# A change to a kernel

A Trainium2 kernel in Tile. Each change is traced through the code before it is run; then its result is given, and at the end why.

## The inputs

From the reference program:

~~~python
kernel_name = 'mk_conv_seq_d2_conv_nchw192_8c7def'
~~~

The reference program's inputs, by name, type and shape:

~~~text
x: float32 [16, 192, 56, 56]
L0_conv_norm1_g: float32 [192]
L0_conv_norm1_b: float32 [192]
L0_conv_qkv_w: float32 [192, 576]
L0_conv_qkv_b: float32 [576]
L0_conv_proj_w: float32 [192, 192]
L0_conv_proj_b: float32 [192]
L0_conv_rel_bias: float32 [169, 6]
L0_conv_norm2_g: float32 [192]
L0_conv_norm2_b: float32 [192]
L0_conv_fc1_w: float32 [192, 768]
L0_conv_fc1_b: float32 [768]
L0_conv_fc2_w: float32 [768, 192]
L0_conv_fc2_b: float32 [192]
L1_conv_w1: float32 [48, 192]
L1_conv_gamma: float32 [48]
L1_conv_beta: float32 [48]
L1_conv_running_mean: float32 [48]
L1_conv_running_var: float32 [48]
L1_conv_w2: float32 [1728, 48]
L1_conv_b2: float32 [1728]
L1_conv_bias: float32 [192]
~~~

## The kernel

This version passes the check below. Parts that the changes do not touch are left out, as marked.

~~~python
from contextlib import ExitStack
import concourse.bass as bass
import concourse.tile as tile
from concourse import mybir
from concourse.masks import make_identity
from concourse._compat import with_exitstack
F32 = mybir.dt.float32
AF = mybir.ActivationFunctionType
ALU = mybir.AluOpType
AX = mybir.AxisListType
DIM, HEADS, HD = 192, 6, 32
C0, C1 = 128, 64
IMG = 56
NTOK = IMG * IMG
WS, SHIFT = 7, 3
NWIN = IMG // WS
N = WS * WS
T = WS * IMG
PW = 64 + N
HALF = IMG // 2
STEPS = NWIN // 2
HID = 4 * DIM
NFC = HID // 128
RED = DIM // 4
NTAP = 4
SCALE = HD ** -0.5
EPS = 1e-5
MASKED = -3.0e38
LAST = IMG - SHIFT
PR = 14
# ... lines 31 to 58 left out
):
    nc = tc.nc
    B = x.shape[0]
    NS = B * STEPS
    ctx.enter_context(nc.allow_non_contiguous_dma(reason="parameters, once"))
    const = ctx.enter_context(tc.tile_pool(name="const", bufs=1))
    xpool = ctx.enter_context(tc.tile_pool(name="xpool", bufs=3))
    work = ctx.enter_context(tc.tile_pool(name="work", bufs=2))
    one = ctx.enter_context(tc.tile_pool(name="one", bufs=1))
    small = ctx.enter_context(tc.tile_pool(name="small", bufs=4))
    psum = ctx.enter_context(tc.tile_pool(name="psum", bufs=1, space=bass.MemoryType.PSUM))
    def bank(name, k):
        return psum.tile([128, 512], F32, tag=f"bank{k}", name=name)
    def banks(name, k):
# ... lines 73 to 271 stand in the diff
        const.tile([128, 2 * HEADS, 64], F32, tag=f"prob{i}", name=f"prob{i}") for i in range(4)
# ... lines 273 to 280 stand in the diff
        return (
            x0[:, 1:, :].rearrange("p (h r) c -> p h r c", h=2)[:, :, s : s + WS, :],
            x1[:, 1 + s : 1 + s + WS, :],
        )
    def flat_of(i):
# ... lines 286 to 292 stand in the diff
        v0, v1 = flat_of(i)
        s0 = one.tile([128, 2, T], F32, tag=f"sq0{side}", name=f"sq0_{key}")
        s1 = one.tile([128, T], F32, tag=f"sq1{side}", name=f"sq1_{key}")
        if engine is nc.scalar:
            nc.scalar.activation(s0, v0, AF.Square)
            nc.scalar.activation(s1, v1, AF.Square)
        else:
            engine.tensor_tensor(s0, v0, v0, ALU.mult)
            engine.tensor_tensor(s1, v1, v1, ALU.mult)
        sqs[key] = s0, s1
    def norm_stats(key, i, side):
        v0, v1 = flat_of(i)
        s0, s1 = sqs.pop(key)
        st = bank(f"st_{key}", side)
# ... lines 307 to 311 left out
                    mm(st[p : p + 32, :T], lhs, rhs, k == 0, k == 1)
        stats[side] = st
    def norm_devs(keys):
        sides = sorted(keys)
        d = one.tile([128, T], F32, tag="dev", name=f"dev_{keys[sides[0]]}")
        mean = {s: slice(s * 64, s * 64 + 64) for s in sides}
        var = {s: slice(64 - s * 64, 128 - s * 64) for s in sides}
        for s in sides:
            nc.scalar.activation(d[var[s]], stats[s][mean[s], :T], AF.Square)
        for s in sides:
            nc.vector.tensor_tensor(d[var[s]], stats[s][var[s], :T], d[var[s]], ALU.subtract)
        p = slice(0, 128) if len(sides) == 2 else var[sides[0]]
        nc.scalar.activation(d[p], d[p], AF.Sqrt, bias=eps_t[p])
        table(AF.Gelu)
# ... lines 326 to 332 stand in the diff
            v = one.tile([128, 2, T], F32, tag=tag, name=f"dv_{keys[side]}")
# ... lines 334 to 343 stand in the diff
        w1_ = win1[:, :, 0:N].rearrange("p w (r c) -> p r w c", c=WS)
        cut = WS - SHIFT
        for ws, cs, at, n in (
            (slice(0, NWIN - 1), slice(0, WS), SHIFT, NWIN - 1),
            (slice(NWIN - 1, NWIN), slice(0, cut), IMG - cut, 1),
            (slice(NWIN - 1, NWIN), slice(cut, WS), 0, 1),
        ):
            m = n * (cs.stop - cs.start)
# ... lines 352 to 358 stand in the diff
                    ALU.mult,
# ... lines 360 to 366 stand in the diff
                    ALU.mult,
                )
    def norm2_scale(i, dv):
        v0, v1 = flat_of(i)
        y0 = one.tile([128, 2, T], F32, tag="yn0", name=f"yn0_{i}")
        y1 = one.tile([128, T], F32, tag="yn1", name=f"yn1_{i}")
        nc.gpsimd.tensor_tensor(y0, v0, dv, ALU.mult)
        for h in range(2):
            p = slice(h * 64, h * 64 + 64)
            nc.gpsimd.tensor_tensor(y1[p], v1[p], dv[p, h], ALU.mult)
        return y0, y1
    def long(dst, w, cols, r0, start):
        for h in range(2):
            mm(dst[h], w[:, 0, cols], r0[h], start, not start)
# ... lines 381 to 384 left out
    def attention_qk(i):
        r0 = [win0[:, h, :, 0:N] for h in range(2)]
        r1 = win1[:, :, 0:N]
        q4 = one.tile([128, 2, T], F32, tag="q4", name=f"q4_{i}")
        q2 = one.tile([128, T], F32, tag="q2", name=f"q2_{i}")
# ... lines 390 to 398 left out
        pk, pq, pe = ps
# ... lines 400 to 409 left out
        for a in range(2):
# ... lines 411 to 413 left out
            for h in range(2):
                p = slice(64 + h * HD, 64 + (h + 1) * HD)
                g = a * 2 + h
                nc.scalar.activation(
# ... lines 418 to 420 left out
                    bias=qkb[p, 2:3],
                )
        return q4, q2
    def attention_v(i):
        pvs = [banks(f"pv_{i}_{blk}", k) for blk, k in ((0, 2), (1, 0))]
        def at(blk, e, h):
# ... lines 427 to 443 left out
        whole(1, False)
        return pvs
    def attention_v_out(pvs):
        for blk, pv in enumerate(pvs):
            src = pv.rearrange("p h (w n) -> p h w n", w=2)[:, :, :, 0:DIM]
            src = src.rearrange("p h w (g j d) -> p h w g j d", j=2, d=HD)
            for s in range(2):
                for j in range(2):
                    for h in range(2):
                        dst = vbd[j * 64 : j * 64 + N, h].rearrange(
                            "p (b w s) g (j d) -> p b w s g j d", b=2, s=2, j=2
                        )[:, blk, :, s, :, j, :]
                        f = src[s * 64 : s * 64 + N, h, :, :, j, :]
                        if j == 0:
# ... lines 458 to 464 stand in the diff
            sc = banks(f"sc_{i}_{wp}", (1, 2, 0, 1)[wp])
            for g in range(3):
                for r in range(2):
                    p = slice(r * 64, r * 64 + 64)
                    for s in range(2):
                        w = wp * 2 + s
                        m = 64 - s * (64 - N)
                        cols = slice(w * N, w * N + m)
                        mm(
                            sc[s * 64 : s * 64 + m, r, g * 2 * N : (g + 1) * 2 * N],
                            q4[p, g, cols] if g < 2 else q2[p, cols],
                            kbd[p, g, w].rearrange("p h t -> p (h t)"),
                            True,
                            True,
# ... lines 479 to 481 left out
            nc.vector.tensor_tensor(e, sc[:PW, :, : HEADS * N], rel, ALU.add)
            es.append(e)
            ehs.append(e.rearrange("p a (h k) -> p (a h) k", k=N))
        def top(wp):
            t = small.tile([PW, 2 * HEADS, 1], F32, tag="top", name=f"top_{i}_{wp}")
            nc.vector.tensor_reduce(t, ehs[wp], AX.X, ALU.max)
            nc.vector.tensor_tensor(
                ehs[wp], ehs[wp], t.broadcast_to([PW, 2 * HEADS, N]), ALU.subtract
            )
            nc.scalar.activation(es[wp], es[wp], AF.Exp)
        def share(wp):
            t = small.tile([PW, 2 * HEADS, 1], F32, tag="tot", name=f"tot_{i}_{wp}")
            nc.vector.tensor_reduce(t, ehs[wp], AX.X, ALU.add)
            nc.vector.reciprocal(t, t)
# ... lines 496 to 512 stand in the diff
            for g in range(3):
                h = a * HEADS + 2 * g
                nc.tensor.transpose(
                    pt[:, a, g * PW : (g + 1) * PW],
                    prob[wp][:PW, h : h + 2, :].rearrange("p h k -> p (h k)"),
                    ident[:PW, :PW],
                )
        prt = one.tile([128, 2, 3 * PW], F32, tag="prt", name=f"prt_{i}_{wp}", bufs=4)
        nc.scalar.copy(prt, pt[:, :, : 3 * PW])
        return prt
    def attention_weigh(po, po1, wp, prt):
        for s in range(2):
            w = wp * 2 + s
            for a, g in ((0, 0), (0, 1), (1, 0), (1, 1), (0, 2), (1, 2)):
                r, k = (g, a) if g < 2 else (a, 2)
                o = po[:, a] if g < 2 else po1
                at = (g if g < 2 else a) * 64
# ... lines 530 to 536 left out
    def attention_values(i, prts):
        po, po1 = banks(f"po_{i}", 0), bank(f"po1_{i}", 1)
        for wp in range(4):
            attention_weigh(po, po1, wp, prts[wp])
        o = one.tile([128, 3, WS, NWIN, WS], F32, tag="o", name=f"o_{i}")
        for k, src in enumerate((po[:, 0], po[:, 1], po1)):
            nc.scalar.copy(
                o[:, k].rearrange("p r w c -> p w r c"),
                src[:, :T].rearrange("p (w r c) -> p w r c", r=WS, c=WS),
            )
        return o.rearrange("p k r w c -> p k (r w c)")
    def project(i, o):
        pp1, pp = bank(f"pp1_{i}", 0), banks(f"pp_{i}", 1)
        for a in range(2):
            mm(pp1[a * 64 : a * 64 + 64, :T], wp0[:, C0:DIM], o[:, a], True, False)
        mm(pp1[:, :T], wp2, o[:, 2], False, True)
        for a in range(2):
            mm(pp[:, a, :T], wp0[:, 0:C0], o[:, a], True, False)
        for a in range(2):
            p = slice(a * 64, a * 64 + 64)
            mm(pp[:, a, :T], wp1[p], o[p, 2], False, True)
        v0, v1 = rows_of(i)
        q1 = pp1[:, :T].rearrange("p (r c) -> p r c", c=IMG)
        q0 = pp[:, :, :T].rearrange("p h (r c) -> p h r c", c=IMG)
# ... lines 561 to 571 stand in the diff
        def cols(f):
            return slice(f * 128, (f + 1) * 128)
        def take(f):
            phs[f] = banks(f"ph_{i}_{f}", (1, 2, 0)[f % 3])
            dsts[f] = [phs[f][:, h, :T] for h in range(2)]
        def gelu(f):
            nc.scalar.activation(hid[:, f], phs[f][:, :, :T], AF.Gelu, bias=f1b[:, f : f + 1])
        for f in range(3):
            take(f)
            long(dsts[f], wf1, cols(f), y0, True)
        for f in range(3):
            short(dsts[f], wf1, cols(f), y1, False)
            gelu(f)
# ... lines 585 to 591 left out
    def mlp_second(i, hid, turn):
        pf1, pf = bank(f"pf1_{i}", 0), banks(f"pf_{i}", 2)
        for f in range(NFC):
            for a in range(2):
                mm(
                    pf1[a * 64 : a * 64 + 64, :T],
                    wf2[:, f, C0:DIM],
                    hid[:, f, a],
                    f == 0,
                    f == NFC - 1,
                )
        for f in range(NFC):
            for a in range(2):
                mm(pf[:, a, :T], wf2[:, f, 0:C0], hid[:, f, a], f == 0, f == NFC - 1)
            if f >= 2:
                turn(f - 2)
        return pf1, pf
    sums = {}
    def mlp_out(i, pf1, pf):
        b, s = divmod(i, STEPS)
        if s == 0:
# ... lines 613 to 622 stand in the diff
        nc.vector.tensor_reduce(pooled, sums.pop(b), AX.X, ALU.add)
        x0, x1 = images[b]
        nc.gpsimd.tensor_copy(x0[:, 0, :], x0[:, IMG, :])
# ... lines 626 to 648 stand in the diff
        y = work.tile([128, PR, IMG], F32, tag="y", name=f"y_{b}_{n}", bufs=3)
        nc.scalar.activation(
# ... lines 651 to 663 stand in the diff
                dst, src, wt[:, kc, t : t + 1], dst, ALU.mult, ALU.add
            )
        tap(0, y[:, :, 1:], up[:, :, : IMG - 1])
        tap(2, y[:, :, : IMG - 1], up[:, :, 1:])
# ... lines 668 to 674 stand in the diff
        if kc:
            halves = [(slice(h * 64, h * 64 + 64), slice(C0, DIM), lo + h * HALF) for h in range(2)]
        for p, c, at in halves:
            k = min(PR, LAST - at)
# ... lines 679 to 686 stand in the diff
        ready = []
        while k and convs and "wt" in convs[0]:
            c = convs[0]
            ready.append((c["b"], c["wt"], c["n"]))
            c["n"] += 1
            k -= 1
# ... lines 693 to 700 stand in the diff
            norm_stats(keys[0], i + 2, 0)
# ... lines 702 to 727 stand in the diff
        table(AF.Sqrt)
        ys = [(*c, conv_begin(*c)) for c in conv_ready(2)]
        prts = []
# ... lines 731 to 741 stand in the diff
            norm_squares(f"1_{i + 3}", i + 3, 0, nc.gpsimd)
        o = attention_values(i, prts) if has(i) else None
        for c in ys:
# ... lines 745 to 762 stand in the diff
    "x",
    "L0_conv_norm1_g",
    "L0_conv_norm1_b",
    "L0_conv_qkv_w",
    "L0_conv_qkv_b",
    "L0_conv_proj_w",
    "L0_conv_proj_b",
    "L0_conv_rel_bias",
    "L0_conv_norm2_g",
    "L0_conv_norm2_b",
    "L0_conv_fc1_w",
    "L0_conv_fc1_b",
    "L0_conv_fc2_w",
# ... lines 776 to 786 left out
def _window_masks():
    import numpy as np
    late = np.arange(WS) >= WS - SHIFT
    ys, xs = np.repeat(late, WS), np.tile(late, WS)
    m = np.zeros((PW, 2, 2, N), np.float32)
    for s in range(2):
        for row in range(2):
            for pair in range(2):
                cut = np.zeros((N, N), bool)
# ... lines 796 to 824 left out
~~~

## The check

Each version is built for the chip and then run in the instruction-level simulator with its race detector on. The run must end, and the outputs must be finite and agree with the reference within bounds. A version can fail by a data race, a semaphore race, a deadlock, NaN or inf, wrong values, a read of memory that it has not written, or a refusal by the build. The simulator fills memory that was never written with NaN and refuses most reads of bytes that still belong to an earlier tile. Tile gives a tile its slot at its first write; tiles of one tag take their slots in the order in which the code first writes them, while other ready work may be reordered; a deadlock over slots is found when the kernel is built.

## Change 1, to the kernel above

~~~diff
--- before.py
+++ after.py
@@ -73,199 +73,87 @@
         return psum.tile([128, 2, 512], F32, tag=f"banks{k}", name=name)
     def mm(dst, lhs, rhs, start, stop):
         nc.tensor.matmul(dst, lhs, rhs, start=start, stop=stop, skip_group_check=True)
-    def load_x(b, queue):
+    def new_x(b):
         t0 = xpool.tile([128, IMG + 1, IMG], F32, tag="x0", name=f"x0_{b}")
         t1 = xpool.tile([128, HALF + 1, IMG], F32, tag="x1", name=f"x1_{b}")
+        return t0, t1
+    def load_x(b, queue):
+        t0, t1 = new_x(b)
         queue.dma_start(t0[:, 1 : 1 + LAST], x[b, 0:C0, SHIFT:IMG])
         queue.dma_start(t0[:, 1 + LAST : 1 + IMG], x[b, 0:C0, 0:SHIFT])
         queue.dma_start(t1[0:64, 1 : 1 + HALF], x[b, C0:DIM, SHIFT : SHIFT + HALF])
         queue.dma_start(t1[64:128, 1 : 1 + LAST - HALF], x[b, C0:DIM, SHIFT + HALF : IMG])
         queue.dma_start(t1[64:128, 1 + LAST - HALF : 1 + HALF], x[b, C0:DIM, 0:SHIFT])
         return t0, t1
-    images = {0: load_x(0, nc.sync)}
-    ident = const.tile([128, 128], F32, tag="ident", name="ident")
-    make_identity(nc, ident)
-    eps_t = const.tile([128, 1], F32, tag="eps", name="eps_t")
-    nc.vector.memset(eps_t, EPS)
-    sel = const.tile([128, 3, 32], F32, tag="sel", name="sel")
-    nc.vector.memset(sel, 0.0)
-    nc.vector.memset(sel[:, 0], 1.0 / DIM)
-    nc.vector.memset(sel[0:64, 1], 1.0 / DIM)
-    nc.vector.memset(sel[64:128, 2], 1.0 / DIM)
-    ones = one.tile([128, 128], F32, tag="e", name="ones", bufs=4)
-    nc.vector.memset(ones, 1.0 / DIM)
-    def column(src, lo, name, n=128):
-        t = const.tile([n, 1], F32, tag=name, name=name)
-        nc.scalar.dma_start(t, src[lo : lo + n].rearrange("(p o) -> p o", o=1))
-        return t
-    def column2(src, name):
-        t = const.tile([128, 1], F32, tag=name, name=name)
+    def load_rows(t0, t1, b, lo, hi, queue):
         for h in range(2):
-            nc.scalar.dma_start(
-                t[h * 64 : h * 64 + 64], src[C0:DIM].rearrange("(p o) -> p o", o=1)
-            )
-        return t
-    def rows2(dst, src):
+            base = h * HALF
+            for a, e, off in (
+                (base + lo, min(base + hi, LAST), SHIFT),
+                (max(base + lo, LAST), base + hi, -LAST),
+            ):
+                if a < e:
+                    queue.dma_start(t0[:, 1 + a : 1 + e], x[b, 0:C0, a + off : e + off])
+                    queue.dma_start(
+                        t1[h * 64 : h * 64 + 64, 1 + a - base : 1 + e - base],
+                        x[b, C0:DIM, a + off : e + off],
+                    )
+    images = {}
+    def rows2(dst, src, queue):
         for h in range(2):
-            nc.scalar.dma_start(dst[h * 64 : h * 64 + 64], src[C0:DIM])
-    g10, g11 = column(norm1_g, 0, "g10"), column2(norm1_g, "g11")
-    be10, be11 = column(norm1_b, 0, "be10"), column2(norm1_b, "be11")
-    g20, g21 = column(norm2_g, 0, "g20"), column2(norm2_g, "g21")
-    be20, be21 = column(norm2_b, 0, "be20"), column2(norm2_b, "be21")
-    f2b0, f2b1 = column(fc2_b, 0, "f2b0"), column2(fc2_b, "f2b1")
-    pb0, pb1 = column(proj_b, 0, "pb0"), column2(proj_b, "pb1")
-    cb0, cb1 = column(conv_bias, 0, "cb0"), column2(conv_bias, "cb1")
-    def fold(raw0, raw1, g0, g1, dst0, dst1, n, name):
-        nc.vector.tensor_scalar(dst0, raw0, g0, None, ALU.mult)
-        nc.vector.tensor_scalar(dst1, raw1, g1, None, ALU.mult)
+            queue.dma_start(dst[h * 64 : h * 64 + 64], src[C0:DIM])
+    def columns(sources, tag, name, queue, k):
+        n = sum(count for _, count in sources)
+        rows = one.tile([n, 256], F32, tag=tag, name=f"{name}_rows")
+        at = 0
+        for src, count in sources:
+            queue.dma_start(rows[at : at + count, 0:DIM], src.rearrange("(r c) -> r c", c=DIM))
+            at += count
+        nc.vector.tensor_copy(rows[:, DIM:256], rows[:, C0:DIM])
+        pt = bank(f"{name}_p", k)
+        for c in range(2):
+            nc.tensor.transpose(
+                pt[:, c * n : (c + 1) * n], rows[:, c * 128 : (c + 1) * 128], ident[:n, :n]
+            )
+        cols = const.tile([128, 2, n], F32, tag=name, name=name)
+        nc.vector.tensor_copy(cols.rearrange("p c n -> p (c n)"), pt[:, 0 : 2 * n])
+        return [(cols[:, 0, r : r + 1], cols[:, 1, r : r + 1]) for r in range(n)]
+    def fold_scale(raw, g, dst):
+        for c in range(2):
+            nc.vector.tensor_scalar(dst[:, c], raw[:, c], g[c], None, ALU.mult)
+    def fold_means(dst, n, name, k):
         half = n // 2
-        pm = banks(f"{name}_m", 0)
+        pm = banks(f"{name}_m", k)
         for c in range(2):
             cs = slice(c * half, (c + 1) * half)
-            mm(pm[:, c, :half], ones, dst0[:, cs], True, False)
-            mm(pm[:, c, :half], ones[0:64], dst1[0:64, cs], False, True)
-        for d in (dst0, dst1):
-            dv = d.rearrange("p (c n) -> p c n", c=2)
-            nc.vector.tensor_tensor(dv, dv, pm[:, :, :half], ALU.subtract)
-    def shift(dst, raw0, raw1, lo, n, be0, be1):
-        mm(dst, raw0[:, lo : lo + n], be0, True, False)
-        mm(dst, raw1[0:64, lo : lo + n], be1[0:64], False, True)
-    raw = one.tile([128, 2, 3 * DIM], F32, tag="hid", name="raw")
-    nc.scalar.dma_start(raw[:, 0], qkv_w[0:C0])
-    rows2(raw[:, 1], qkv_w)
-    eff = one.tile([128, 2, 3 * DIM], F32, tag="kbd", name="eff")
-    fold(raw[:, 0], raw[:, 1], g10, g11, eff[:, 0], eff[:, 1], 3 * DIM, "fq")
+            mm(pm[:, c, :half], ones, dst[:, 0, cs], True, False)
+            mm(pm[:, c, :half], ones[0:64], dst[0:64, 1, cs], False, True)
+        return pm
+    def fold_center(dst, n, pm):
+        for c in range(2):
+            dv = dst[:, c].rearrange("p (c n) -> p c n", c=2)
+            nc.vector.tensor_tensor(dv, dv, pm[:, :, : n // 2], ALU.subtract)
+    def shift(dst, raw, lo, n, be):
+        mm(dst, raw[:, 0, lo : lo + n], be[0], True, False)
+        mm(dst, raw[0:64, 1, lo : lo + n], be[1][0:64], False, True)
+    ident = const.tile([128, 128], F32, tag="ident", name="ident")
+    eps_t = const.tile([128, 1], F32, tag="eps", name="eps_t")
+    junk = const.tile([1, 1], F32, tag="junk", name="junk")
+    sel = const.tile([128, 3, 32], F32, tag="sel", name="sel")
+    ones = one.tile([128, 128], F32, tag="e", name="ones", bufs=4)
     wqkv = const.tile([128, 2, 3 * DIM], F32, tag="wqkv", name="wqkv")
-    for to, lo, n, s in (
-        (0, 0, 128, SCALE),
-        (128, DIM, 128, 1.0),
-        (256, 128, 64, SCALE),
-        (320, DIM + 128, 64, 1.0),
-        (384, 2 * DIM, DIM, 1.0),
-    ):
-        nc.vector.tensor_scalar(
-            wqkv[:, :, to : to + n], eff[:, :, lo : lo + n], s, None, ALU.mult
-        )
     qkb = const.tile([128, 3], F32, tag="qkb", name="qkb")
-    for dst, at, lo, n in ((0, 0, 0, 128), (1, 0, DIM, 128), (2, 0, 128, 64), (2, 64, DIM + 128, 64)):
-        nc.scalar.dma_start(
-            qkb[at : at + n, dst : dst + 1], qkv_b[lo : lo + n].rearrange("(p o) -> p o", o=1)
-        )
-    pq = bank("qkb_p", 0)
-    shift(pq[:, 0:1], raw[:, 0], raw[:, 1], 0, 128, be10, be11)
-    shift(pq[:, 1:2], raw[:, 0], raw[:, 1], DIM, 128, be10, be11)
-    shift(pq[0:64, 2:3], raw[:, 0], raw[:, 1], 128, 64, be10, be11)
-    shift(pq[64:128, 2:3], raw[:, 0], raw[:, 1], DIM + 128, 64, be10, be11)
-    nc.vector.tensor_tensor(qkb, qkb, pq[:, 0:3], ALU.add)
-    nc.vector.tensor_scalar(qkb[:, 0:1], qkb[:, 0:1], SCALE, None, ALU.mult)
-    nc.vector.tensor_scalar(qkb[0:64, 2:3], qkb[0:64, 2:3], SCALE, None, ALU.mult)
     wp0 = const.tile([128, DIM], F32, tag="wp0", name="wp0")
-    nc.scalar.dma_start(wp0, proj_w[0:C0])
     wp1 = const.tile([128, C0], F32, tag="wp1", name="wp1")
-    rows2(wp1, proj_w[:, 0:C0])
     wp2 = const.tile([128, 128], F32, tag="wp2", name="wp2")
-    nc.vector.memset(wp2, 0.0)
-    for h in range(2):
-        nc.scalar.dma_start(
-            wp2[h * 64 : h * 64 + 64, h * 64 : h * 64 + 64], proj_w[C0:DIM, C0:DIM]
-        )
-    bv0, bv1 = column(qkv_b, 2 * DIM, "bv0"), column(qkv_b, 2 * DIM + 128, "bv1", 64)
-    pv = bank("bv_p", 1)
-    shift(pv[:, 0:1], raw[:, 0], raw[:, 1], 2 * DIM, 128, be10, be11)
-    shift(pv[0:64, 1:2], raw[:, 0], raw[:, 1], 2 * DIM + 128, 64, be10, be11)
-    nc.vector.tensor_tensor(bv0, bv0, pv[:, 0:1], ALU.add)
-    nc.vector.tensor_tensor(bv1, bv1, pv[0:64, 1:2], ALU.add)
-    pv = bank("pb_p", 0)
-    mm(pv[:, 0:1], wp0[:, 0:C0], bv0, True, False)
-    mm(pv[:, 0:1], wp1[0:64], bv1, False, True)
-    for h in range(2):
-        p = slice(h * 64, h * 64 + 64)
-        mm(pv[p, 1:2], wp0[:, C0:DIM], bv0, True, False)
-        mm(pv[p, 1:2], wp2[0:64, 0:64], bv1, False, True)
-    nc.vector.tensor_tensor(pb0, pb0, pv[:, 0:1], ALU.add)
-    nc.vector.tensor_tensor(pb1, pb1, pv[:, 1:2], ALU.add)
-    rawf = one.tile([128, 2, HID], F32, tag="hid", name="rawf")
-    nc.scalar.dma_start(rawf[:, 0], fc1_w[0:C0])
-    rows2(rawf[:, 1], fc1_w)
     wf1 = const.tile([128, 2, HID], F32, tag="wf1", name="wf1")
-    fold(rawf[:, 0], rawf[:, 1], g20, g21, wf1[:, 0], wf1[:, 1], HID, "ff")
     f1b = const.tile([128, NFC], F32, tag="f1b", name="f1b")
-    nc.scalar.dma_start(f1b, fc1_b.rearrange("(f p) -> p f", p=128))
-    pf = bank("f1b_p", 1)
-    for f in range(NFC):
-        shift(pf[:, f : f + 1], rawf[:, 0], rawf[:, 1], f * 128, 128, be20, be21)
-    nc.vector.tensor_tensor(f1b, f1b, pf[:, :NFC], ALU.add)
     wf2 = const.tile([128, NFC, DIM], F32, tag="wf2", name="wf2")
-    nc.scalar.dma_start(wf2, fc2_w.rearrange("(f p) n -> p f n", p=128))
-    rel_r = work.tile([PW, N, HEADS], F32, tag="y", name="rel_r", bufs=3)
-    nc.vector.memset(rel_r, 0.0)
-    mask_t = one.tile([PW, 2, 2, N], F32, tag="prt", name="mask_t", bufs=4)
-    nc.scalar.dma_start(mask_t, win_mask)
-    side = 2 * WS - 1
-    for j in range(2):
-        for yq in range(WS):
-            q = j * 64 + yq * WS
-            nc.sync.dma_start(
-                rel_r[q : q + WS].rearrange("p (y x) h -> p y (x h)", y=WS),
-                bass.AP(
-                    rel_bias.tensor,
-                    yq * side * HEADS,
-                    [[HEADS, WS], [side * HEADS, WS], [1, WS * HEADS]],
-                ),
-            )
     bias_t = const.tile([PW, 2, 2, 2, HEADS * N], F32, tag="bias_t", name="bias_t")
-    rel_hk = rel_r[:, ::-1, :].rearrange("p k h -> p h k")
-    for r in range(2):
-        for e in range(2):
-            for half in range(2):
-                for g in range(3):
-                    h = 2 * half if g < 2 else 4
-                    row_b = g == 1 or (g == 2 and half == 1)
-                    cut = mask_t[:, int(r and row_b), e, :].rearrange("p (o k) -> p o k", o=1)
-                    nc.vector.tensor_tensor(
-                        bias_t[:, r, e, half].rearrange("p (h k) -> p h k", k=N)[:, 2 * g : 2 * g + 2],
-                        rel_hk[:, h : h + 2],
-                        cut.broadcast_to([PW, 2, N]),
-                        ALU.add,
-                    )
-    w1n = one.tile([RED, 3, 64], F32, tag="prt", name="w1n", bufs=4)
-    nc.scalar.dma_start(w1n, w1.rearrange("r (k c) -> r k c", c=64))
-    w1d = one.tile([RED, 2, 64], F32, tag="prt", name="w1d", bufs=4)
-    for h in range(2):
-        nc.vector.tensor_copy(w1d[:, h], w1n[:, 2])
     w1t = const.tile([128, 2, RED], F32, tag="w1t", name="w1t")
-    pt = bank("w1p", 0)
-    nc.tensor.transpose(
-        pt[:, 0:RED], w1n[:, 0:2].rearrange("r k c -> r (k c)"), ident[:RED, :RED]
-    )
-    nc.tensor.transpose(pt[:, 64 : 64 + RED], w1d.rearrange("r k c -> r (k c)"), ident[:RED, :RED])
-    nc.vector.tensor_copy(
-        w1t, pt[:, 0:128].rearrange("p (k r) -> p k r", k=2)[:, :, 0:RED]
-    )
-    w2n = one.tile([128, 2, NTAP, RED], F32, tag="prt", name="w2n", bufs=4)
-    w2v = w2.rearrange("(c t) r -> c t r", t=9)[:, 0:NTAP, :]
+    w2n = const.tile([128, 2, NTAP, RED], F32, tag="w2n", name="w2n")
     b2t = const.tile([128, 2, NTAP], F32, tag="b2t", name="b2t")
-    b2v = b2.rearrange("(c t) -> c t", t=9)[:, 0:NTAP]
-    nc.scalar.dma_start(w2n[:, 0], w2v[0:C0])
-    nc.scalar.dma_start(b2t[:, 0], b2v[0:C0])
-    rows2(w2n[:, 1], w2v)
-    rows2(b2t[:, 1], b2v)
-    w2t = const.tile([RED, 2, NTAP, 128], F32, tag="w2t", name="w2t")
-    for kc in range(2):
-        pt = bank(f"w2p_{kc}", kc)
-        for t in range(NTAP):
-            nc.tensor.transpose(pt[:RED, t * 128 : (t + 1) * 128], w2n[:, kc, t, :], ident)
-        nc.vector.tensor_copy(w2t[:, kc].rearrange("p t c -> p (t c)"), pt[:RED, :])
-    ga, bt = column(gamma, 0, "ga", RED), column(beta, 0, "bt", RED)
-    rm, rv = column(running_mean, 0, "rm", RED), column(running_var, 0, "rv", RED)
-    bn_s = const.tile([RED, 1], F32, tag="bn_s", name="bn_s")
-    bn_b = const.tile([RED, 1], F32, tag="bn_b", name="bn_b")
-    nc.scalar.activation(bn_s, rv, AF.Sqrt, bias=eps_t[:RED])
-    nc.vector.reciprocal(bn_s, bn_s)
-    nc.vector.tensor_tensor(bn_s, bn_s, ga, ALU.mult)
-    nc.vector.tensor_tensor(bn_b, rm, bn_s, ALU.mult)
-    nc.vector.tensor_tensor(bn_b, bt, bn_b, ALU.subtract)
-    nc.vector.tensor_scalar(bn_s, bn_s, 1.0 / NTOK, None, ALU.mult)
+    bn = const.tile([128, 4, RED], F32, tag="bn", name="bn")
     kbd = one.tile([128, 3, NWIN, 2, N], F32, tag="kbd", name="kbd")
     vbd = const.tile([128, 2, NWIN, HEADS // 2, 64], F32, tag="vbd", name="vbd")
     prob = [
@@ -273,8 +161,11 @@
     ]
     win0 = const.tile([128, 2, NWIN, 64], F32, tag="win0", name="win0")
     win1 = const.tile([128, NWIN, 64], F32, tag="win1", name="win1")
-    for t in [kbd, vbd, win0, win1] + prob:
-        nc.gpsimd.memset(t, 0.0)
+    raw_all = one.tile([128, 2, 6 * DIM + HID], F32, tag="hid", name="raw")
+    raw, eff = raw_all[:, :, 0 : 3 * DIM], raw_all[:, :, 3 * DIM : 6 * DIM]
+    rawf = raw_all[:, :, 6 * DIM :]
+    rel_r = work.tile([PW, N, HEADS], F32, tag="y", name="rel_r", bufs=3)
+    mask_t = one.tile([PW, 2, 2, N], F32, tag="prt", name="mask_t", bufs=4)
     def rows_of(i):
         x0, x1 = images[i // STEPS]
         s = (i % STEPS) * WS
@@ -286,7 +177,6 @@
         v0, v1 = rows_of(i)
         return v0.rearrange("p h r c -> p h (r c)"), v1.rearrange("p r c -> p (r c)")
     sqs, stats = {}, {}
-    junk = const.tile([1, 1], F32, tag="junk", name="junk")
     def table(func):
         nc.scalar.activation(junk, eps_t[0:1], func)
     def norm_squares(key, i, side, engine):
@@ -326,7 +216,7 @@
         nc.vector.reciprocal(d[p], d[p])
         stats.clear()
         return d
-    def norm_spread(keys, d):
+    def norm_spread(keys, d, queues=(nc.sync,)):
         out = {}
         for side in sorted(keys, reverse=True):
             tag = ("dv1", "sq01")[side]
@@ -334,10 +224,10 @@
             for h in range(2):
                 at = 64 - side * 64 + h * 32
                 for p in range(0, 128, 32):
-                    nc.sync.dma_start(v[p : p + 32, h], d[at : at + 32])
+                    queues[p // 32 % len(queues)].dma_start(v[p : p + 32, h], d[at : at + 32])
             out[side] = v
         return out
-    def norm1_scale(i, dv):
+    def norm1_scale(i, dv, engine):
         v0, v1 = rows_of(i)
         b4 = dv.rearrange("p h (r c) -> p h r c", c=IMG)
         w0 = win0[:, :, :, 0:N].rearrange("p h w (r c) -> p h r w c", c=WS)
@@ -352,7 +242,7 @@
             def wide(v):
                 return v[..., at : at + m]
             for h in range(2):
-                nc.vector.tensor_tensor(
+                engine.tensor_tensor(
                     w0[:, h, :, ws, cs],
                     wide(v0[:, h]).rearrange("p r (w c) -> p r w c", w=n),
                     wide(b4[:, h]).rearrange("p r (w c) -> p r w c", w=n),
@@ -360,7 +250,7 @@
                 )
             for h in range(2):
                 p = slice(h * 64, h * 64 + 64)
-                nc.vector.tensor_tensor(
+                engine.tensor_tensor(
                     w1_[p, :, ws, cs],
                     wide(v1[p]).rearrange("p r (w c) -> p r w c", w=n),
                     wide(b4[p, h]).rearrange("p r (w c) -> p r w c", w=n),
@@ -458,7 +348,7 @@
                             nc.vector.tensor_copy(dst, f)
                         else:
                             nc.scalar.copy(dst, f)
-    def attention_scores(i, q4, q2):
+    def attention_scores(i, q4, q2, between=None):
         last = i % STEPS == STEPS - 1
         es, ehs = [], []
         def add(wp):
@@ -496,17 +386,27 @@
             nc.gpsimd.tensor_tensor(
                 prob[wp][:PW, :, 0:N], ehs[wp], t.broadcast_to([PW, 2 * HEADS, N]), ALU.mult
             )
-        add(0)
-        add(1)
-        top(0)
-        add(2)
-        top(1)
-        add(3)
-        top(2)
-        share(0)
-        top(3)
-        for wp in range(1, 4):
-            share(wp)
+        if between is None:
+            add(0)
+            top(0)
+            add(1)
+            top(1)
+            share(0)
+            add(2)
+            top(2)
+            share(1)
+            add(3)
+            top(3)
+            share(2)
+        else:
+            for wp in range(4):
+                add(wp)
+            between()
+            top(0)
+            for wp in range(3):
+                top(wp + 1)
+                share(wp)
+        share(3)
     def attention_turn(i, wp):
         pt = banks(f"pt_{i}_{wp}", wp % 2)
         for a in range(2):
@@ -561,11 +461,11 @@
         rolls = ((0, IMG - SHIFT, SHIFT), (IMG - SHIFT, IMG, 0))
         for lo, hi, to in rolls:
             xs = v1[:, :, to : to + hi - lo]
-            nc.vector.scalar_tensor_tensor(xs, q1[:, :, lo:hi], pb1, xs, ALU.add, ALU.add)
+            nc.vector.scalar_tensor_tensor(xs, q1[:, :, lo:hi], pb[1], xs, ALU.add, ALU.add)
         for a in range(2):
             for lo, hi, to in rolls:
                 xs = v0[:, a, :, to : to + hi - lo]
-                nc.vector.scalar_tensor_tensor(xs, q0[:, a, :, lo:hi], pb0, xs, ALU.add, ALU.add)
+                nc.vector.scalar_tensor_tensor(xs, q0[:, a, :, lo:hi], pb[0], xs, ALU.add, ALU.add)
     def mlp_first(i, yn, hid, between):
         y0, y1 = [yn[0][:, h] for h in range(2)], yn[1]
         phs, dsts = {}, {}
@@ -613,10 +513,10 @@
             sums[b] = small.tile([128, 2, STEPS], F32, tag="sums", name=f"sums_{b}")
         v0, v1 = flat_of(i)
         nc.vector.scalar_tensor_tensor(
-            v1, pf1[:, :T], f2b1, v1, ALU.add, ALU.add, accum_out=sums[b][:, 1, s : s + 1]
+            v1, pf1[:, :T], f2b[1], v1, ALU.add, ALU.add, accum_out=sums[b][:, 1, s : s + 1]
         )
         nc.vector.scalar_tensor_tensor(
-            v0, pf[:, :, :T], f2b0, v0, ALU.add, ALU.add, accum_out=sums[b][:, 0, s : s + 1]
+            v0, pf[:, :, :T], f2b[0], v0, ALU.add, ALU.add, accum_out=sums[b][:, 0, s : s + 1]
         )
     def taps_pool(b):
         pooled = small.tile([128, 2, 1], F32, tag="pooled", name=f"pooled_{b}")
@@ -626,23 +526,27 @@
         nc.vector.tensor_copy(x1[0:64, 0, :], x1[64:128, HALF, :])
         nc.vector.tensor_copy(x1[64:128, 0, :], x1[0:64, HALF, :])
         return pooled
-    def taps_first(b, pooled):
+    def taps(b, pooled):
         pt = bank(f"t_{b}", 1)
         for kc in range(2):
-            mm(pt[:RED, 0:1], w1t[:, kc, :], pooled[:, kc, :], kc == 0, kc == 1)
-        tt = small.tile([RED, 1], F32, tag="tt", name=f"tt_{b}")
-        nc.scalar.activation(tt, pt[:RED, 0:1], AF.Relu, bias=bn_b, scale=bn_s)
-        return tt
-    def taps_second(b, tt):
-        pw = bank(f"w_{b}", 1)
-        for kc in range(2):
-            for t in range(NTAP):
-                c = kc * NTAP + t
-                mm(pw[:, c : c + 1], w2t[:, kc, t, :], tt, True, True)
+            mm(pt[:, 0:RED], pooled[:, kc].broadcast_to([128, 128]), w1t[:, kc], kc == 0, kc == 1)
+        tt = small.tile([128, 1, RED], F32, tag="tt", name=f"tt_{b}", bufs=1)
+        nc.vector.tensor_tensor(tt[:, 0], pt[:, 0:RED], bn[:, 0], ALU.mult)
+        nc.vector.tensor_tensor(tt[:, 0], tt[:, 0], bn[:, 1], ALU.add)
+        tw = small.tile([128, 2 * NTAP, RED], F32, tag="tw", name=f"tw_{b}", bufs=1)
+        nc.vector.scalar_tensor_tensor(
+            tw,
+            tt.broadcast_to([128, 2 * NTAP, RED]),
+            0.0,
+            w2n.rearrange("p k t r -> p (k t) r"),
+            ALU.max,
+            ALU.mult,
+        )
         wt = small.tile([128, 2, NTAP], F32, tag="wt", name=f"wt_{b}")
-        nc.vector.tensor_tensor(
-            wt, pw[:, : 2 * NTAP].rearrange("p (k t) -> p k t", t=NTAP), b2t, ALU.add
-        )
+        nc.vector.tensor_reduce(
+            wt.rearrange("p k (t o) -> p (k t) o", o=1), tw, AX.X, ALU.add
+        )
+        nc.vector.tensor_tensor(wt, wt, b2t, ALU.add)
         return wt
     def conv_begin(b, wt, n):
         kc, lo = (0, n * PR) if n < 4 else (1, (n - 4) * PR)
@@ -651,13 +555,13 @@
             y,
             images[b][kc][:, lo : lo + PR],
             AF.Identity,
-            bias=(cb0, cb1)[kc],
+            bias=cb[kc],
             scale=wt[:, kc, 1:2],
         )
         return y
     def conv_rest(b, wt, n, y):
         kc, lo = (0, n * PR) if n < 4 else (1, (n - 4) * PR)
-        xk, cb = images[b][kc], (cb0, cb1)[kc]
+        xk, cbk = images[b][kc], cb[kc]
         up, cur = xk[:, lo : lo + PR], xk[:, lo + 1 : lo + 1 + PR]
         def tap(t, dst, src):
             nc.vector.scalar_tensor_tensor(
@@ -668,7 +572,7 @@
         if n in (3, 5):
             p = slice(0, 128) if kc == 0 else slice(64, 128)
             nc.vector.tensor_copy(
-                y[p, LAST - 3 * PR, :], cb[p].broadcast_to([p.stop - p.start, IMG])
+                y[p, LAST - 3 * PR, :], cbk[p].broadcast_to([p.stop - p.start, IMG])
             )
         tap(3, y[:, :, 1:], cur[:, :, : IMG - 1])
         halves = [(slice(0, 128), slice(0, C0), lo)]
@@ -679,8 +583,8 @@
             nc.sync.dma_start(out[b, c, at + SHIFT : at + SHIFT + k], y[p, 0:k])
             if k < PR:
                 nc.sync.dma_start(out[b, c, 0 : PR - k], y[p, k:PR])
+    ctx.enter_context(tc.manual_schedule())
     yns, convs, qs, dvs = {}, [], {}, {}
-    ctx.enter_context(tc.manual_schedule())
     def has(i):
         return 0 <= i < NS
     def conv_ready(k):
@@ -693,8 +597,7 @@
             if c["n"] == 6:
                 convs.pop(0)
         return ready
-    norm_squares("1_0", 0, 0, nc.gpsimd)
-    for i in range(-2, NS + 2):
+    def stats_of(i):
         keys = {}
         if has(i + 2):
             keys[0] = f"1_{i + 2}"
@@ -702,26 +605,204 @@
         if has(i - 1):
             keys[1] = f"2_{i - 1}"
             norm_stats(keys[1], i - 1, 1)
+        return keys
+    def tail_of(i, o):
+        if o is not None:
+            project(i, o)
+            norm_squares(f"2_{i}", i, 1, nc.scalar)
+        if has(i + 1):
+            attention_v_out(attention_v(i + 1))
+    make_identity(nc, ident)
+    nc.vector.memset(eps_t, EPS)
+    nc.vector.memset(sel, 0.0)
+    nc.vector.memset(sel[:, 0], 1.0 / DIM)
+    nc.vector.memset(sel[0:64, 1], 1.0 / DIM)
+    nc.vector.memset(sel[64:128, 2], 1.0 / DIM)
+    nc.vector.memset(ones, 1.0 / DIM)
+    nc.vector.memset(rel_r, 0.0)
+    nc.vector.memset(wp2, 0.0)
+    images[0] = new_x(0)
+    load_rows(*images[0], 0, 0, WS, nc.sync)
+    nc.scalar.dma_start(raw[:, 0], qkv_w[0:C0])
+    rows2(raw[:, 1], qkv_w, nc.scalar)
+    g1, be1, bq, bk, bv = columns(
+        ((norm1_g, 1), (norm1_b, 1), (qkv_b, 3)), "q2", "cols1", nc.scalar, 0
+    )
+    load_rows(*images[0], 0, WS, 2 * WS, nc.sync)
+    load_rows(*images[0], 0, 2 * WS, HALF, nc.sync)
+    nc.sync.dma_start(mask_t, win_mask)
+    side = 2 * WS - 1
+    for j in range(2):
+        for yq in range(WS):
+            q = j * 64 + yq * WS
+            nc.sync.dma_start(
+                rel_r[q : q + WS].rearrange("p (y x) h -> p y (x h)", y=WS),
+                bass.AP(
+                    rel_bias.tensor,
+                    yq * side * HEADS,
+                    [[HEADS, WS], [side * HEADS, WS], [1, WS * HEADS]],
+                ),
+            )
+    nc.gpsimd.memset(win0, 0.0)
+    nc.gpsimd.memset(win1, 0.0)
+    norm_squares("1_0", 0, 0, nc.gpsimd)
+    fold_scale(raw, g1, eff)
+    keys = stats_of(-2)
+    pm = fold_means(eff, 3 * DIM, "fq", 0)
+    dvs.update(norm_spread(keys, norm_devs(keys), (nc.sync, nc.scalar)))
+    norm_squares("1_1", 1, 0, nc.gpsimd)
+    fold_center(eff, 3 * DIM, pm)
+    for to, lo, n, s in (
+        (0, 0, 128, SCALE),
+        (128, DIM, 128, 1.0),
+        (256, 128, 64, SCALE),
+        (320, DIM + 128, 64, 1.0),
+        (384, 2 * DIM, DIM, 1.0),
+    ):
+        nc.vector.tensor_scalar(
+            wqkv[:, :, to : to + n], eff[:, :, lo : lo + n], s, None, ALU.mult
+        )
+    pq = bank("qkb_p", 1)
+    for c, at, lo, n, be, bias in (
+        (0, 0, 0, 128, be1, bq[0]),
+        (1, 0, DIM, 128, be1, bk[0]),
+        (2, 0, 128, 64, be1, bq[1]),
+        (2, 64, DIM + 128, 64, be1, bk[1]),
+    ):
+        p = slice(at, at + n)
+        shift(pq[p, c : c + 1], raw, lo, n, be)
+        nc.vector.tensor_tensor(qkb[p, c : c + 1], bias[p], pq[p, c : c + 1], ALU.add)
+    nc.vector.tensor_scalar(qkb[:, 0:1], qkb[:, 0:1], SCALE, None, ALU.mult)
+    nc.vector.tensor_scalar(qkb[0:64, 2:3], qkb[0:64, 2:3], SCALE, None, ALU.mult)
+    for t in [kbd, vbd] + prob:
+        nc.gpsimd.memset(t, 0.0)
+    keys = stats_of(-1)
+    dev = norm_devs(keys)
+    norm1_scale(0, dvs.pop(0), nc.vector)
+    dvs.update(norm_spread(keys, dev))
+    norm_squares("1_2", 2, 0, nc.gpsimd)
+    qs[0] = attention_qk(0)
+    images[1] = load_x(1, nc.sync)
+    nc.gpsimd.dma_start(wp0, proj_w[0:C0])
+    rows2(wp1, proj_w[:, 0:C0], nc.gpsimd)
+    for h in range(2):
+        p = slice(h * 64, h * 64 + 64)
+        nc.gpsimd.dma_start(wp2[p, p], proj_w[C0:DIM, C0:DIM])
+    nc.gpsimd.dma_start(rawf[:, 0], fc1_w[0:C0])
+    rows2(rawf[:, 1], fc1_w, nc.gpsimd)
+    rel_hk = rel_r[:, ::-1, :].rearrange("p k h -> p h k")
+    for r in range(2):
+        for e in range(2):
+            for half in range(2):
+                for g in range(3):
+                    h = 2 * half if g < 2 else 4
+                    row_b = g == 1 or (g == 2 and half == 1)
+                    cut = mask_t[:, int(r and row_b), e, :].rearrange("p (o k) -> p o k", o=1)
+                    nc.vector.tensor_tensor(
+                        bias_t[:, r, e, half].rearrange("p (h k) -> p h k", k=N)[
+                            :, 2 * g : 2 * g + 2
+                        ],
+                        rel_hk[:, h : h + 2],
+                        cut.broadcast_to([PW, 2, N]),
+                        ALU.add,
+                    )
+    tail_of(-1, None)
+    g2, be2, f2b, pb, cb = columns(
+        ((norm2_g, 1), (norm2_b, 1), (fc2_b, 1), (proj_b, 1), (conv_bias, 1)),
+        "sq11",
+        "cols2",
+        nc.gpsimd,
+        0,
+    )
+    nc.gpsimd.dma_start(f1b, fc1_b.rearrange("(f p) -> p f", p=128))
+    nc.gpsimd.dma_start(wf2, fc2_w.rearrange("(f p) n -> p f n", p=128))
+    def proj_bias():
+        pv = bank("bv_p", 1)
+        for c, n in ((0, 128), (1, 64)):
+            shift(pv[0:n, c : c + 1], raw, 2 * DIM + c * 128, n, be1)
+            nc.vector.tensor_tensor(bv[c][0:n], bv[c][0:n], pv[0:n, c : c + 1], ALU.add)
+        pv = bank("pb_p", 0)
+        mm(pv[:, 0:1], wp0[:, 0:C0], bv[0], True, False)
+        mm(pv[:, 0:1], wp1[0:64], bv[1][0:64], False, True)
+        for h in range(2):
+            p = slice(h * 64, h * 64 + 64)
+            mm(pv[p, 1:2], wp0[:, C0:DIM], bv[0], True, False)
+            mm(pv[p, 1:2], wp2[0:64, 0:64], bv[1][0:64], False, True)
+        for c in range(2):
+            nc.vector.tensor_tensor(pb[c], pb[c], pv[:, c : c + 1], ALU.add)
+    def mlp_weights():
+        fold_scale(rawf, g2, wf1)
+        pm = fold_means(wf1, HID, "ff", 2)
+        pf = bank("f1b_p", 1)
+        for f in range(NFC):
+            shift(pf[:, f : f + 1], rawf, f * 128, 128, be2)
+        fold_center(wf1, HID, pm)
+        nc.vector.tensor_tensor(f1b, f1b, pf[:, :NFC], ALU.add)
+    def taps_weights():
+        w1n = one.tile([RED, 3, 64], F32, tag="prt", name="w1n", bufs=4)
+        nc.gpsimd.dma_start(w1n, w1.rearrange("r (k c) -> r k c", c=64))
+        w1d = one.tile([RED, 2, 64], F32, tag="prt", name="w1d", bufs=4)
+        for h in range(2):
+            nc.vector.tensor_copy(w1d[:, h], w1n[:, 2])
+        pt = bank("w1p", 0)
+        nc.tensor.transpose(
+            pt[:, 0:RED], w1n[:, 0:2].rearrange("r k c -> r (k c)"), ident[:RED, :RED]
+        )
+        nc.tensor.transpose(
+            pt[:, 64 : 64 + RED], w1d.rearrange("r k c -> r (k c)"), ident[:RED, :RED]
+        )
+        nc.vector.tensor_copy(
+            w1t, pt[:, 0:128].rearrange("p (k r) -> p k r", k=2)[:, :, 0:RED]
+        )
+        w2v = w2.rearrange("(c t) r -> c t r", t=9)[:, 0:NTAP, :]
+        b2v = b2.rearrange("(c t) -> c t", t=9)[:, 0:NTAP]
+        nc.gpsimd.dma_start(w2n[:, 0], w2v[0:C0])
+        nc.gpsimd.dma_start(b2t[:, 0], b2v[0:C0])
+        rows2(w2n[:, 1], w2v, nc.gpsimd)
+        rows2(b2t[:, 1], b2v, nc.gpsimd)
+        for k, v in enumerate((running_var, running_mean, gamma, beta)):
+            nc.gpsimd.dma_start(
+                bn[:, k], v.rearrange("(o r) -> o r", o=1).broadcast_to([128, RED])
+            )
+        s, m, g, b = (bn[:, k] for k in range(4))
+        nc.scalar.activation(s, s, AF.Sqrt, bias=eps_t)
+        nc.vector.reciprocal(s, s)
+        nc.vector.tensor_tensor(s, s, g, ALU.mult)
+        nc.vector.tensor_tensor(m, m, s, ALU.mult)
+        nc.vector.tensor_tensor(m, b, m, ALU.subtract)
+        nc.vector.tensor_scalar(s, s, 1.0 / NTOK, None, ALU.mult)
+    for i, extra in ((0, (proj_bias, mlp_weights)), (1, (taps_weights,))):
+        attention_scores(
+            i, *qs.pop(i), lambda: norm1_scale(i + 1, dvs.pop(0), nc.gpsimd)
+        )
+        qs[i + 1] = attention_qk(i + 1)
+        for e in extra:
+            e()
+        keys = stats_of(i)
+        dev = norm_devs(keys)
+        dvs.update(norm_spread(keys, dev))
+        prts = [attention_turn(i, wp) for wp in range(4)]
+        if 1 in keys:
+            yns[i - 1] = norm2_scale(i - 1, dvs.pop(1))
+        norm_squares(f"1_{i + 3}", i + 3, 0, nc.gpsimd)
+        tail_of(i, attention_values(i, prts))
+    for i in range(2, NS + 2):
+        keys = stats_of(i)
         dev = norm_devs(keys) if keys else None
         if has(i + 1):
-            norm1_scale(i + 1, dvs.pop(0))
+            norm1_scale(i + 1, dvs.pop(0), nc.vector)
         if keys:
             dvs.update(norm_spread(keys, dev))
-        if (i + 3) % STEPS == 0 and 0 < (i + 3) // STEPS < B:
+        if (i + 3) % STEPS == 0 and (i + 3) // STEPS < B:
             b = (i + 3) // STEPS
             images[b] = load_x(b, nc.sync)
-        taps = convs[-1] if convs and "pooled" in convs[-1] else None
         def between():
-            if taps:
-                taps["tt"] = taps_first(taps["b"], taps.pop("pooled"))
             for b, wt, n in conv_ready(1):
                 conv_rest(b, wt, n, conv_begin(b, wt, n))
-        hid = None
-        if has(i - 2):
-            hid = one.tile([128, NFC, 2, T], F32, tag="hid", name=f"hid_{i - 2}")
-            mlp_first(i - 2, yns.pop(i - 2), hid, between)
-        else:
-            between()
+            if convs and "pooled" in convs[-1]:
+                convs[-1]["wt"] = taps(convs[-1]["b"], convs[-1].pop("pooled"))
+        hid = one.tile([128, NFC, 2, T], F32, tag="hid", name=f"hid_{i - 2}")
+        mlp_first(i - 2, yns.pop(i - 2), hid, between)
         if has(i):
             table(AF.Exp)
             attention_scores(i, *qs.pop(i))
@@ -731,11 +812,7 @@
         def turn(wp):
             if has(i):
                 prts.append(attention_turn(i, wp))
-        if hid is not None:
-            mlp_out(i - 2, *mlp_second(i - 2, hid, turn))
-        else:
-            for wp in range(4):
-                turn(wp)
+        mlp_out(i - 2, *mlp_second(i - 2, hid, turn))
         if 1 in keys:
             yns[i - 1] = norm2_scale(i - 1, dvs.pop(1))
         if has(i + 3):
@@ -745,18 +822,12 @@
             conv_rest(*c)
         if has(i + 1):
             qs[i + 1] = attention_qk(i + 1)
-        if taps:
-            taps["wt"] = taps_second(taps["b"], taps.pop("tt"))
-        if o is not None:
-            project(i, o)
-            norm_squares(f"2_{i}", i, 1, nc.scalar)
-        if has(i + 1):
-            attention_v_out(attention_v(i + 1))
-        if has(i - 2) and (i - 2) % STEPS == STEPS - 1:
+        tail_of(i, o)
+        if (i - 2) % STEPS == STEPS - 1:
             b = (i - 2) // STEPS
             convs.append({"b": b, "n": 0, "pooled": taps_pool(b)})
     c = convs.pop()
-    wt = taps_second(c["b"], taps_first(c["b"], c["pooled"]))
+    wt = taps(c["b"], c["pooled"])
     for n in range(6):
         conv_rest(c["b"], wt, n, conv_begin(c["b"], wt, n))
 _INS = [
~~~

### Trace

1. Hunks in order.
 - `new_x`, `load_rows`, `columns`, `fold_scale`, `fold_means`, `fold_center` and `shift` replace the straight-line parameter preparation. Row tiles take tags `q2` and `sq11`; PSUM takes `bank0` and `banks{k}`.
 - `raw_all` takes tag `hid`. `ones` keeps tag `e`, `bufs=4`. `rel_r` keeps `y`, and `mask_t` keeps `prt`.
 - `junk` moves. `norm_spread` takes queues, and `norm1_scale` takes an engine.
 - `attention_scores` gets `between` and a new order of add, top and share.
 - The two tap functions become one `taps`. `w2n` and `bn` become const tiles, and `w2t` goes.
 - `pb0`, `f2b0`, `cb0` and the like become pairs `pb`, `f2b`, `cb`.
 - `manual_schedule` is entered before the preparation, which is now interleaved with steps -2 to 1. The loop over `i` starts at 2.

2. `columns`: is the channel layout right? `rows[:, 0:DIM]` is loaded, then `rows[:, DIM:256]` copies columns 128..191. Transposing columns 0..127 gives channels 0..127; columns 128..255 give channels 128..191 twice. For `cols1`, n = 1+1+3 = 5, so five pairs unpack into `g1, be1, bq, bk, bv`. `bk[1][64:128]` holds k channels 128..191, which is what row `(2, 64, DIM + 128, 64, be1, bk[1])` needs. `ident[:5, :5]` is written by `make_identity(nc, ident)` earlier. The layout holds.

3. `load_rows(*images[0], 0, 0, 7)`: h=0 gives rows 0..7 from x rows 3..10. For h=1, base is 28, giving rows 28..35 from x rows 31..38. For lo=14, hi=28, h=1: 42..53 from 45..56, then `(53, 56, -53)` from x rows 0..3. The destinations `1 + a - base` are 15..26 and 26..29, inside the 29 rows. All 56 rows are covered.

4. `raw_all`: 2·(1152+768) = 3840 floats against `hid` at 6·2·392 = 4704, so the slot does not grow. Its last readers are `shift(pf..., rawf, ...)` and `shift(pv..., raw, ...)` in the extras of i=0. The first `hid_0` comes at i=2. That ordering can be met.

5. Other borrowed tags.
 - `q2`: `cols1_rows` is done before `attention_qk(0)` allocates `q2_0`.
 - `sq11`: `cols2_rows` is last read by its transposes, before `norm_squares("2_0", ...)` in `tail_of(0, ...)`.
 - `prt`: `mask_t` ends in the `bias_t` loop, before `prt_0_0`. `w1n` and `w1d` come after `attention_values(0, prts)` has read the four of step 0 and are read within `taps_weights`, before the turns of step 1.
 - `y`: `rel_r` also ends in the `bias_t` loop. These can all drain in written order.

6. `taps`: `pooled[:, kc].broadcast_to([128, 128])` as stationary operand gives the same sum on all 128 output partitions, [128, 48]. `bn[:, 0]` is scale over NTOK and `bn[:, 1]` is b − m·s. `max` with 0.0 performs the Relu, then the product with `w2n` is reduced over r. `w2n` and `bn` are filled at i=1, long before the first `taps`. The algebra agrees with the removed path.

7. New space: `w2n` 1536 bytes, `bn` 768, `tw` 1536, `tt` 192 per partition, against a removed `w2t` of 2·4·128·4 = 4096 and the many single-column tiles. There is no net growth of note.

8. Statistics by hand. `stats_of(-2)` takes `1_0` and spreads to `dvs[0]`. `stats_of(-1)` takes `1_1`; `norm1_scale(0, dvs.pop(0), nc.vector)` precedes the next spread. At i=0 the lambda pops the spread of `1_1` for step 1, and `keys` is `{0: "1_2"}`. At i=1, `keys` is `{0: "1_3", 1: "2_0"}`, and `2_0` was squared in `tail_of(0, ...)`. `norm_squares("1_4", ...)` at i=1 uses `images[1]`, loaded after `attention_qk(0)`. The keys match.

9. Tag `e`: how many live tiles meet its four slots? `ones = one.tile([128, 128], F32, tag="e", name="ones", bufs=4)` is first written by `nc.vector.memset(ones, 1.0 / DIM)`. Its readers are the matmuls in `fold_means`, called twice: for `"fq"` before the loops, and for `"ff"` inside `mlp_weights`. A slot is released only after all accessors, so `ones` lives until the `"ff"` matmuls.
 The allocation of the scores tile `e` lies in left-out lines 479-481. What is printed is the write `nc.vector.tensor_tensor(e, sc[...], rel, ALU.add)`, `es.append(e)`, a variable name equal to the tag, and `ones` carrying an explicit `bufs=4` in a pool of `bufs=1`. That override fits four scores tiles of one step, and the four are live at once in the old order as well: `add(3)` stood before `share(0)`. Sharing of the tag is thus strongly indicated, though not printed.

10. When is `mlp_weights` reached? The loop `for i, extra in ((0, (proj_bias, mlp_weights)), ...)` first calls `attention_scores(0, ...)`, then `attention_qk(1)`, then the extras. With `between` given, the scores run `for wp in range(4): add(wp)` before anything else.
 Slot count: `ones` holds one; `add(0)`, `add(1)`, `add(2)` take the other three. `add(3)` needs a fifth tile. Candidates for release are the score tiles, of which `e` of wp 0 comes first, last read by `share(0)`, and `ones`, last read by `fold_means(wf1, HID, "ff", 2)`. Both come later in the text.

11. Can either release run ahead of `add(3)`? `share(0)` starts with a `nc.vector.tensor_reduce`, behind `add(3)` on VectorE. The `"ff"` matmuls read `wf1`, written by `fold_scale(rawf, g2, wf1)` as `nc.vector.tensor_scalar`, also behind `add(3)` on VectorE. The kernel is under `tc.manual_schedule()`, now entered before all this, so the written order per engine stands; the Trainium skill describes VectorE's queue as strict FIFO.
 The cycle: `add(3)` waits for a slot; the slot of `ones` waits for the `"ff"` matmuls; those wait for `fold_scale`; that waits behind `add(3)`. The slot of wp 0 closes a similar cycle through `share(0)`.

12. Would the base kernel meet this? There both folds were written before `manual_schedule` and before any scores tile, so `ones` was free by the first `add`. The delayed `"ff"` fold is what stretches the lifetime of `ones` across four allocations.

13. Remaining places. `norm1_scale(i + 1, ..., nc.gpsimd)` uses SBUF operands only, so the rule against GpSimd touching PSUM is respected. The PSUM tags in the extras (`bank1`, `bank0`, `banks2`, `bank1`, `bank0`) follow one another with readers written before the next allocation; `pm` in `banks2` and `pf` in `bank1` are distinct. `wp2[p, p]` loads diagonal blocks after the vector memset. Nothing else closes badly.

14. Weighing: the one fault is the `e` slot cycle, certain on every schedule once tag and count are shared, and met when the kernel is built, ahead of any run. The residual doubt is the unprinted allocation line of `e`. The forecast is a deadlock over slots at `add(3)` of step 0.

Verdict before the run: it deadlocks (chance of passing: 10 in 100).

### Result

The version deadlocked.

~~~text
DeadlockException: Deadlock detected!
Tile e_0_3_442 (needed by I-443, InstTensorTensor from kernel.py::372) is waiting for a slot of tag 'e' of pool 'one' (bufs=4); all of that tag's slots are held by e_0_0_397, e_0_1_412, e_0_2_427, ones_77.
Tile pq_1_491 (needed by I-495, InstMatmult from kernel.py::75) is waiting for a slot of tag 'banks1' of pool 'psum' (bufs=1); all of that tag's slots are held by sc_0_3_429.
If the tiles on a line above must be live at the same time, raise bufs= for their tag or give some of them another tag.
  line 892, in kernel: with _tile.TileContext(nc) as tc:
~~~

## Trying a fix

Steps 9 to 11 found it: `ones_77` and `e_0_0` to `e_0_2` hold the four slots of tag 'e' that `e_0_3` needs. The line on `pq_1` and `sc_0_3` follows, since `add(3)` reads `sc_0_3`. `ones` needs a slot outside 'e' until the "ff" matmuls.

~~~diff
--- before.py
+++ after.py
@@ -141,5 +141,5 @@
     junk = const.tile([1, 1], F32, tag="junk", name="junk")
     sel = const.tile([128, 3, 32], F32, tag="sel", name="sel")
-    ones = one.tile([128, 128], F32, tag="e", name="ones", bufs=4)
+    ones = one.tile([128, 128], F32, tag="prt", name="ones", bufs=4)
     wqkv = const.tile([128, 2, 3 * DIM], F32, tag="wqkv", name="wqkv")
     qkb = const.tile([128, 3], F32, tag="qkb", name="qkb")
~~~

Tag `e` then serves only the four score tiles of a step. In `prt`, `ones` and `mask_t` take two of four slots; both have their last readers written before `prt_0_0`, so the turns of step 0 can proceed. The 512 bytes of `ones` fit a `prt` slot of 2712 bytes, so no space is added. The remaining risk is a race or second deadlock in the interleaved preparation that the build stopped short of showing. Chance of passing: 77 in 100.

The patched version passed the check.

The run confirms the build finishes and the outputs agree in the simulator; the patched version was not run on a chip. The patch cures the fault and keeps the late "ff" fold and the interleaving. It ties the slots of `prt` to `ones`: a turn of step 0 that takes the slot of `ones` waits for the "ff" matmuls, already earlier in TensorE's order. A const tile for `ones` would also break the cycle, for 512 bytes more per partition.

## Why change 1 failed

A slot is held until its tile's last accessor, and an allocation whose slot can only be freed by work that is, or waits for, an instruction written behind it on the same engine never proceeds. This is Tile's slot behaviour joined with the written order that `tc.manual_schedule()` fixes.

In the first kernel both folds stood before `manual_schedule` and before any scores tile, so `ones` had its last reader ahead of the first `add`. That order was the protection.

On a chip. The build stops while the instructions are being ordered, so no program exists and nothing reaches a chip.

The trace in hindsight. The forecast was right, and steps 9 to 11 decided it. Step 9 inferred the shared tag from `bufs=4` and the variable name; the message settles it by naming tag `e` of pool `one`. The trace did not foresee the line on `banks1`, a consequence of the first. The pass of the patched version, which moves only `ones`, agrees with step 13 that nothing else in the change closes badly in this check.

To carry over. When setup work is moved among the main steps under a manual schedule, check each setup tile that borrows a rotating tag: count its slot together with the step's live tiles of that tag, and see whether its last reader is now written after the allocation that needs the slot.
